# A change to a kernel

A Trainium2 kernel in raw Bass. Each change is traced through the code before it is run; then its result is given, and at the end why.

## The inputs

From the reference program:

~~~python
kernel_name = 'mk_seq_postln_d1_jaxref_r8_1f2560'
_drawn_inputs = setup_inputs
def setup_inputs(seed: int=0):
    np.random.seed(seed)
    _w = jnp.asarray
    def _L0_attn_setup():
        import jax, jax.numpy as jnp
        import numpy as np
        import math
        NUM_HEADS = 16
        key = jax.random.key(seed)
        ks = jax.random.split(key, 5)
        B, S, D = (2, 256, 256)
        scale = 1.0 / math.sqrt(D)
        return {'x': jax.random.normal(ks[0], (B, S, D), dtype=jnp.float32), 'Wq': jax.random.normal(ks[1], (D, D), dtype=jnp.float32) * scale, 'Wk': jax.random.normal(ks[2], (D, D), dtype=jnp.float32) * scale, 'Wv': jax.random.normal(ks[3], (D, D), dtype=jnp.float32) * scale, 'Wp': jax.random.normal(ks[4], (D, D), dtype=jnp.float32) * scale}
    _L0_attn_in = _L0_attn_setup()
    def _L0_ffn_setup():
        import jax, jax.numpy as jnp
        import numpy as np
        H, I, E, K = (256, 96, 8, 2)
        NUM_LOADED = 8
        key = jax.random.key(seed)
        ks = jax.random.split(key, 5)
        scale = 0.02
        return {'hidden_states': jax.random.normal(ks[0], (2, 128, H), dtype=jnp.float32), 'router_w': jax.random.normal(ks[1], (E, H), dtype=jnp.float32) * scale, 'gate_w': jax.random.normal(ks[2], (E, I, H), dtype=jnp.float32) * scale, 'up_w': jax.random.normal(ks[3], (E, I, H), dtype=jnp.float32) * scale, 'down_w': jax.random.normal(ks[4], (E, H, I), dtype=jnp.float32) * scale}
    _L0_ffn_in = _L0_ffn_setup()
    _d = {'L0_attn_x': _L0_attn_in['x'], 'L0_attn_Wq': _L0_attn_in['Wq'], 'L0_attn_Wk': _L0_attn_in['Wk'], 'L0_attn_Wv': _L0_attn_in['Wv'], 'L0_attn_Wp': _L0_attn_in['Wp'], 'L0_ffn_router_w': _L0_ffn_in['router_w'], 'L0_ffn_gate_w': _L0_ffn_in['gate_w'], 'L0_ffn_up_w': _L0_ffn_in['up_w'], 'L0_ffn_down_w': _L0_ffn_in['down_w']}
    _x0 = _d['L0_attn_x']
    _d['L0_attn_x'] = jax.random.normal(jax.random.fold_in(jax.random.key(seed), 1), (2, 512, 256), dtype=_x0.dtype)
    del _x0
    return _d
def setup_inputs(seed=0):
    import zlib
    import numpy as np
    out = dict(_drawn_inputs(seed))
    spreads = {}
    factors = {'L0_ffn_router_w': 8.0,
     'L0_ffn_gate_w': 7.777,
     'L0_ffn_up_w': 7.713,
     'L0_ffn_down_w': 7.692}
    for name, (base, spread) in spreads.items():
        noise = np.random.default_rng([zlib.crc32(name.encode()), seed]).standard_normal(out[name].shape)
        drawn = base * np.exp(spread * noise) if base else spread * noise
        out[name] = jnp.asarray(drawn.astype(out[name].dtype))
    for name, factor in factors.items():
        out[name] = (out[name] * factor).astype(out[name].dtype)
    return out
~~~

## The kernel

This version passes the check below. Parts that the changes do not touch are left out, as marked.

~~~python
from contextlib import ExitStack
import concourse.bass as bass
from concourse import mybir
F32 = mybir.dt.float32
F32R = mybir.dt.float32r
BF16 = mybir.dt.bfloat16
U32 = mybir.dt.uint32
ALU = mybir.AluOpType
ACT = mybir.ActivationFunctionType
AX = mybir.AxisListType
P = 128
B, S, D = 2, 512, 256
H, HD = 16, 16
KC = D // P
NT = S // P
QH = 4
NQ = H // QH
G = B * NQ
E, I = 8, 96
EI = E * I
FC = EI // P
EPS = 1e-5
SCALE = HD ** -0.5
MASKED = -1e30
PARTS = ((0, 1, 0), (2, 2, 3))
MAXROW = 96
SLOT = [0, 1, 2, 3, 0, 1, 2, 0]
SLOTS = 4
FILLS = [SLOT[:g + 1].count(SLOT[g]) for g in range(G)]
SEG = [0, 512, 896, 1152]
PTW = 1280
VW = 32
UNITS1 = [(3, [h]) for h in range(4)] + [(2, [h]) for h in range(4)] + [(1, [0, 1]), (1, [2, 3]), (0, [0, 1, 2, 3])]
UNITS2 = [(3 - t, hs) for t, hs in UNITS1]
NU = len(UNITS1)
MASK_MADE = 2
IDENT_MADE = 4
SLOT_MADE = [0, 6, 8, 10]
CONSTS = 12
WARM = 8
CONSTS_ALL = CONSTS + E + 7
MASK_AFTER = [4, 8, 10, 11]
LEAD = NU + 7
def chain(b):
    return [("OTR", b, 0), ("OTR", b, 1), ("Y", b, 0), ("Y", b, 1), ("LN1", b, 0), ("XT", b, 0), ("XT", b, 1),
            ("RL", b, 0), ("RT", b, 0), ("RC", b, 0)]
def make_plan():
    plan = [("PROJ", 0, n) for n in range(4)] + [("V", 0, 0)]
    projections = {2: ("V", 0, 1), 5: ("PROJ", 1, 0), 9: ("PROJ", 1, 1), 14: ("PROJ", 1, 2),
                   LEAD + 4: ("PROJ", 1, 3), LEAD + 12: ("V", 1, 0), LEAD + 16: ("V", 1, 1)}
    links = dict(zip([(5, 2), (5, 4), (5, 6), (5, 8), (6, 0), (6, 2), (6, 4), (6, 6), (6, 8), (7, 1)], chain(0)))
    experts = {(7, 4): ("GU", 0, 0)}
    for s in range(G * NU + LEAD):
        if s < G * NU:
            plan.append(("S1", s // NU, s % NU))
        if s in projections:
            plan.append(projections[s])
        if NU < s < (G + 1) * NU and s % NU in (1, 2):
            plan.append(("NM" if s % NU == 1 else "NL", s // NU - 1, 0))
        if s >= LEAD:
            g, u = divmod(s - LEAD, NU)
            plan.append(("S2", g, u))
            if g >= 1 and u in (2, 4, 6, 8):
                plan.append(("PV", g - 1, u // 2 - 1))
            if g >= 1 and u == 9:
                plan.append(("OC", g - 1, 0))
            if g >= 2 and u == 1:
                plan.append(("OT", g - 2, 0))
            if (g, u) in links:
                plan.append(links[g, u])
            if (g, u) in experts:
                plan.append(experts[g, u])
            if g in (3, 4, 5) and u in (1, 3, 5, 7):
                plan.append(("GH", 0, 4 * (g - 3) + u // 2))
            if g == 6 and u < FC:
                plan.append(("WH", 0, u))
    plan += [("SG", 0, 0), ("GU", 0, 1), ("SG", 0, 1), ("OT", G - 2, 0)] + [("PV", G - 1, j) for j in range(NT)]
    plan += [("OC", G - 1, 0), ("GU", 0, 2), ("SG", 0, 2)]
    links = [("OT", G - 1, 0)] + chain(1)
    n_links = {3: (1, 2), 4: (1, 1), 5: (1, 2), 6: (1, 0), 7: (1, 0), 8: (1, 0)}
    for n in range(3, B * FC + 3):
        back = ((n - 3) // FC, (n - 3) % FC)
        plan += [("CB", *back), ("HL", *back)]
        if n < B * FC:
            plan += [("GU", n // FC, n % FC), ("SG", n // FC, n % FC)]
        before, after = n_links.get(n, (0, 0))
        plan += [links.pop(0) for _ in range(before)]
        plan.append(("DN", *back))
        plan += [links.pop(0) for _ in range(after)]
        if back[1] == FC - 1:
            plan.append(("LN2", back[0], 0))
    assert not links
    return plan
PLAN = make_plan()
EARLY = {s: n for n, s in enumerate([s for s in PLAN[:PLAN.index(("S2", 0, 0))] if s[0] in ("PROJ", "V")])}
LATE = [s for s in PLAN if s[0] in ("PROJ", "V") and s not in EARLY]
EARLY_QK = sum(s[0] == "PROJ" for s in EARLY)
EARLY_V = len(EARLY) - EARLY_QK
MISC = {s: n for n, s in enumerate([s for s in PLAN if s in LATE or s[0] in ("NM", "OT", "OTR", "Y", "XT", "RL", "RT", "RC")])}
def layer_kernel(nc, xT_d, x_d, wqkv_d, wp_d, wr_d, wgu_d, wd_d, out_d):
    with ExitStack() as ctx:
        def sb(name, shape, dt=F32):
            return ctx.enter_context(nc.sbuf_tensor(name, shape, dt))
        def sem(name):
            return ctx.enter_context(nc.semaphore(name))
# ... lines 106 to 108 left out
        gu_raw = early[:, 0:KC * 2 * EI].rearrange("p (k n) -> p k n", k=KC)
        wp = sb("wp", [P, KC, D])
        wd_raw = sb("wd_raw", [P, FC, D])
# ... lines 112 to 115 left out
        gu_hi = qk[0][:, 0:3].rearrange("p a k n -> p (a k n)").rearrange("p (k n) -> p k n", k=KC)
        gu_lo = qk[1][:, 0:3].rearrange("p a k n -> p (a k n)").rearrange("p (k n) -> p k n", k=KC)
# ... lines 118 to 124 left out
        wd_hl = flat[1][:, 0:2 * FC * D].rearrange("p (a c n) -> p a c n", a=2, c=FC)
# ... lines 126 to 137 left out
        stats = sb("stats", [P, 2 * B * NT, 6])
        mv = sb("mv", [P, 2 * B * NT, 2])
        var_eps = sb("var_eps", [P, 2 * B * NT])
        rstd = sb("rstd", [P, 2 * B * NT])
# ... lines 142 to 144 left out
        top = sb("top", [P, NT, E])
        topi = sb("topi", [P, NT, E], U32)
        topf = sb("topf", [P, NT, 2])
        gap = sb("gap", [P, NT])
        th = sb("th", [P, NT])
        wsel = sb("wsel", [P, NT, 2])
        c1 = sb("c1", [P, NT, E])
        coef = sb("coef", [P, NT, E])
# ... lines 153 to 156 left out
        spread = attnT[0:2 * E].rearrange("p k n -> p (k n)")[:, 0:EI]
        spread_r = sb("spread_r", [2 * E, EI], F32R)
        iota_e = sb("iota_e", [P, E])
        minus_half = sb("minus_half", [P, 2])
        bank = [ctx.enter_context(nc.psum_tensor(f"bank{n}", [P, 512], F32)) for n in range(8)]
        s1_bank, s2_bank, pv_bank, misc = bank[0:3], [bank[3], bank[4], bank[6]], bank[5], bank[7]
        proj_bank = bank[3:6]
        ffn_bank, coef_bank, y_bank = bank[0:3], bank[6], bank[3:5]
        def gate_bank(n):
            return ffn_bank[2 * n % 3]
        def up_bank(n):
            return ffn_bank[(2 * n + 1) % 3]
        ld_xT = [sem(n) for n in ("ld_xT0_k0", "ld_xT0_k1", "ld_xT1")]
        ld_wp, ld_x, ld_wr, ld_gu, ld_wd = (sem(n) for n in ("ld_wp", "ld_x", "ld_wr", "ld_gu", "ld_wd"))
        ld_w = [sem(f"ld_w{n}") for n in "qkv"]
        consts = sem("consts")
# ... lines 173 to 191 left out
        m_read = sem("m_read")
# ... lines 193 to 195 left out
        stat_done = sem("stat_done")
        rstd_done = sem("rstd_done")
# ... lines 198 to 205 left out
        gu_hi_done = sem("gu_hi_done")
        gu_split = sem("gu_split")
        wd_hi_done = sem("wd_hi_done")
        wd_split = sem("wd_split")
# ... lines 210 to 220 left out
        def projected(eng, step):
            if step in EARLY:
                eng.wait_ge(proj, EARLY[step] + 1)
                return proj_bank[EARLY[step] % 3]
            eng.wait_ge(m_full, MISC[step] + 1)
            return misc
        block = ctx.enter_context(nc.Block())
        @block.sync
        def _(sp):
            for k in range(KC):
                sp.dma_start(xT[:, k, 0:S], xT_d[:, k, 0:S]).then_inc(ld_xT[k], 16)
            sp.dma_start(wqkv[:, 2], wqkv_d[:, 2]).then_inc(ld_w[2], 16)
            sp.dma_start(xT[:, :, S:2 * S], xT_d[:, :, S:2 * S]).then_inc(ld_xT[KC], 16)
            def fill(g):
                b, c, r = g // NQ, g % NQ // 2, 64 * (g % 2)
                if FILLS[g] > 1:
                    sp.wait_ge(s2, NU * (max(n for n in range(g) if SLOT[n] == SLOT[g]) + 1))
                elif g == 0:
                    sp.wait_ge(slot0_set, 3)
                else:
                    sp.wait_ge(consts, SLOT_MADE[g])
                for part in range(4):
                    sp.wait_ge(qk_lo if part % 2 else qk_hi, 4 * b + 2 * c + part // 2 + 1)
                    for n in range(3):
                        if PARTS[part // 2][n] == part:
                            sp.dma_start(stack[SLOT[g]][HD * n:HD * n + HD, part // 2, :, :].bitcast(F32),
                                         qk[b][r:r + 64, part, c, :].bitcast(F32)).then_inc(filled[SLOT[g]], 16)
            fill(0)
            fill(1)
            fill(2)
            fill(3)
            sp.dma_start(x[:, :, :], x_d).then_inc(ld_x, 16)
            sp.dma_start(wp[:, :, :], wp_d).then_inc(ld_wp, 16)
            sp.dma_start(wr_raw[:, :, :], wr_d).then_inc(ld_wr, 16)
            sp.dma_start(wd_raw[:, :, :], wd_d).then_inc(ld_wd, 16)
            for step, g, u in PLAN:
                if step in ("NM", "NL"):
                    n = 0 if step == "NM" else 1
                    sp.wait_ge((nm_hi, nm_lo)[n], g + 1)
                    sp.dma_start(stack[SLOT[g]][MAXROW + n:MAXROW + n + 1, 1, :, :].bitcast(F32),
                                 nm[n][:, :].bitcast(F32)).then_inc(nm_in[n], 16)
                    if step == "NL" and g == 2:
                        sp.wait_ge(m_full, MISC[LATE[-1]] + 1)
                        sp.dma_start(gu_raw, wgu_d).then_inc(ld_gu, 16)
                if step == "S2" and u == NU - 1:
                    for n in [n for n in range(g + 1, G) if SLOT[n] == SLOT[g]][0:1]:
                        fill(n)
                if step == "LN2":
                    for t in range(g * NT, g * NT + NT, 2):
                        sp.wait_ge(ln_done, (B * NT + t) // 2 + 1)
                        sp.dma_start(out_d[:, t:t + 2, :], x[:, t:t + 2, :]).then_inc(stored, 16)
            sp.wait_ge(stored, 16 * B * NT // 2)
        @block.gpsimd
        def _(pool):
            made = 0
            def make(ins):
                nonlocal made
                made += 1
                ins.then_inc(consts, 1)
                pool.wait_ge(consts, made)
# ... lines 281 to 303 left out
            make(nc.gpsimd.tensor_copy(spread_r[:, :], spread[:, :]))
            pool.wait_ge(ld_wr, 16)
            make(nc.gpsimd.tensor_copy(wr[:, :, 0:E], wr_raw[:, :, :]))
            make(nc.gpsimd.tensor_tensor(wr[:, :, E:2 * E], wr_raw[:, :, :], wr[:, :, 0:E].bitcast(F32), ALU.subtract))
            assert made == CONSTS_ALL
            own = 0
            def then(ins):
                nonlocal own
                own += 1
                ins.then_inc(pool_own, 1)
                pool.wait_ge(pool_own, own)
            for step, g, u in PLAN:
                if step == "S2" and u + 1 in MASK_AFTER:
                    j = MASK_AFTER.index(u + 1)
                    pool.wait_ge(exp_done, NU * g + u + 1)
                    v = pt[:, g % 2, :, SEG[j]:SEG[j] + P]
                    nc.gpsimd.affine_select(out=v, in_=v, compare_op=ALU.is_ge, fill=0.0, base=0,
                                            pattern=[[0, QH], [1, P]], channel_multiplier=-1).then_inc(masked, 1)
                    if g == 5 and j == 0:
                        for n in range(SLOTS):
                            pool.wait_ge(filled[n], 96 * SLOT.count(n))
                    for n in range(2 * j, 2 * j + 2) if g == 5 else range(8 + j, 9 + j) if g == 6 else ():
                        k, cols = n // 6, slice(n % 6 * 256, n % 6 * 256 + 256)
                        pool.wait_ge(gu_hi_done, n + 1)
                        nc.gpsimd.tensor_tensor(gu_lo[:, k, cols], gu_raw[:, k, cols], gu_hi[:, k, cols].bitcast(F32),
                                                ALU.subtract).then_inc(gu_split, 1)
                    for c in range(2 * j, 2 * j + 2) if g == G - 1 and j < FC // 2 else ():
                        pool.wait_ge(wd_hi_done, c + 1)
                        nc.gpsimd.tensor_tensor(wd_hl[:, 1, c, :], wd_raw[:, c, :], wd_hl[:, 0, c, :].bitcast(F32),
                                                ALU.subtract).then_inc(wd_split, 1)
                if step == "LN1" or step == "LN2":
                    first = NT * g if step == "LN1" else NT * (B + g)
                    for n in range(first, first + NT, 2):
                        pool.wait_ge(stat_done, n + 2)
                        then(nc.gpsimd.tensor_scalar(var_eps[:, n:n + 2], mv[:, n:n + 2, 1], EPS, None, ALU.add))
                        nc.gpsimd.tensor_tensor(rstd[:, n:n + 2], var_eps[:, n:n + 2], minus_half[:, :],
                                                ALU.pow).then_inc(rstd_done, 1)
        @block.scalar
        def _(act):
            act.dma_start(wqkv[:, 1], wqkv_d[:, 1]).then_inc(ld_w[1], 16)
            act.dma_start(wqkv[:, 0], wqkv_d[:, 0]).then_inc(ld_w[0], 16)
            for step, g, u in PLAN:
                if step == "PROJ":
                    src = projected(act, (step, g, u))
                    nc.scalar.copy(qk[g][:, 2 * (u % 2), u // 2, :], src[:, :]).then_inc(qk_hi, 1)
                elif step == "V":
                    src = projected(act, (step, g, u))
                    t = g * NT + 2 * u
                    nc.scalar.copy(vv[:, t:t + 2, :, 0:HD],
                                   src[:, :].rearrange("p (t h d) -> p t h d", t=2, h=H)).then_inc(v_done, 1)
                    if (step, g, u) in LATE:
                        act.wait_ge(v_done, 2 * g + u + 1)
                        act.sem_inc(m_read, 1)
                elif step == "GH":
                    if u == 0:
                        act.wait_ge(ld_gu, 16)
                        for n in range(SLOTS):
                            act.wait_ge(filled[n], 96 * SLOT[:NQ].count(n))
                    k, cols = u // 6, slice(u % 6 * 256, u % 6 * 256 + 256)
                    nc.scalar.copy(gu_hi[:, k, cols], gu_raw[:, k, cols]).then_inc(gu_hi_done, 1)
                elif step == "WH":
                    if u == 0:
                        act.wait_ge(ld_wd, 16)
                        act.wait_ge(s2, NU * 6)
                    nc.scalar.copy(wd_hl[:, 0, u, :], wd_raw[:, u, :]).then_inc(wd_hi_done, 1)
                elif step == "NM":
                    act.wait_ge(m_full, MISC[step, g, u] + 1)
                    if g >= 1:
                        act.wait_ge(nm_in[0], 16 * g)
                        act.wait_ge(nm_lo, g)
                    nc.scalar.mul(nm[0][:, :], misc[0:QH * NT, 0:P], -1.0).then_inc(nm_hi, 1)
                elif step == "S2":
                    j, heads = UNITS2[u]
                    w = S - P * j
                    n = NU * g + u
                    act.wait_ge(s2, n + 1)
                    if g >= 2 and u == 0:
                        act.wait_ge(pv, NT * (g - 1))
# ... lines 382 to 384 left out
                elif step == "OC":
                    act.wait_ge(pv, NT * (g + 1))
                    if g >= 2:
                        act.wait_ge(m_full, MISC["OT", g - 2, 0] + 1)
                    nc.scalar.copy(ot[:, g % 2, :], pv_bank[:, :]).then_inc(ot_copied, 1)
                elif step == "OTR":
                    act.wait_ge(m_full, MISC[step, g, u] + 1)
                    if g == 0 and u == 0:
                        act.wait_ge(consts, CONSTS_ALL)
                    nc.scalar.copy(attnT[:, u, :], misc[:, :]).then_inc(m_read, 1)
                elif step == "XT":
                    act.wait_ge(m_full, MISC[step, g, u] + 1)
                    nc.scalar.copy(x1T[:, 0, g, u, :], misc[:, :]).then_inc(x1T_hi, 1)
                elif step == "RL":
                    act.wait_ge(m_full, MISC[step, g, u] + 1)
                    nc.scalar.copy(lgT[:, :], misc[0:2 * E, :]).then_inc(m_read, 1)
                elif step == "RT":
                    act.wait_ge(gap_done, g + 1)
                    nc.scalar.activation(th[:, :], gap[:, :], ACT.Tanh, scale=0.5).then_inc(th_done, 1)
                elif step == "SG":
                    n = FC * g + u
                    act.wait_ge(gate, n + 1)
                    if n == 0:
                        act.wait_ge(gu_split, KC * 6)
                    if n >= 2:
                        act.wait_ge(gated_done, n - 1)
                    nc.scalar.activation(silu_g[:, n % 2, :], gate_bank(n)[:, :], ACT.Silu).then_inc(silu_done, 1)
                elif step == "CB":
                    n = FC * g + u
                    act.wait_ge(hid, n + 1)
                    if n >= 3:
                        act.wait_ge(down, 2 * (n - 2))
                    nc.scalar.copy(h_hl[:, n % 3, 0, :], hidden[:, n % 2, :]).then_inc(hid_hi, 1)
        @block.vector
        def _(dve):
            own = 0
            def then(ins):
                nonlocal own
                own += 1
                ins.then_inc(dve_own, 1)
                dve.wait_ge(dve_own, own)
            def norm_stats(n):
                then(nc.vector.bn_stats(stats[:, n, :], x[:, n % (B * NT), :]))
                nc.vector.bn_aggr(mv[:, n, :], stats[:, n, :]).then_inc(stat_done, 1)
            def norm_apply(n):
                dve.wait_ge(rstd_done, n // 2 + 1)
                for i in range(n, n + 2):
                    t = i % (B * NT)
                    last = nc.vector.tensor_scalar(x[:, t, :], x[:, t, :], mv[:, i, 0:1], rstd[:, i:i + 1],
                                                   ALU.subtract, ALU.mult)
                last.then_inc(ln_done, 1)
            nc.vector.memset(warm[:, :], 0.0).then_inc(warm_set, 1)
            for side in range(2):
                nc.vector.memset(stack[0][0:MAXROW, side].bitcast(F32), 0.0).then_inc(slot0_set, 1)
            nc.vector.memset(stack[0][MAXROW:MAXROW + 2, 0].bitcast(F32), 1.0).then_inc(slot0_set, 1)
            for step, g, u in PLAN:
                if step == "PROJ":
                    side = 2 * (u % 2)
                    src = projected(dve, (step, g, u))
                    dve.wait_ge(qk_hi, 4 * g + u + 1)
                    nc.vector.tensor_tensor(qk[g][:, side + 1, u // 2, :], src[:, :],
                                            qk[g][:, side, u // 2, :].bitcast(F32), ALU.subtract).then_inc(qk_lo, 1)
                    if (step, g, u) in LATE:
                        dve.wait_ge(qk_lo, 4 * g + u + 1)
                        dve.sem_inc(m_read, 1)
                elif step == "S1":
# ... lines 451 to 454 left out
                    if n == 0:
                        dve.wait_ge(consts, MASK_MADE)
                    for m, h in enumerate(heads):
                        scores = s1_bank[n % 3][:, m * w:m * w + w]
                        last = nc.vector.tensor_tensor_reduce(scores, scores, mask[:, S - w:S], 1.0, MASKED, ALU.add,
                                                              ALU.max, mx[:, g % 2, h, t:t + 1])
                    last.then_inc(s1_read, 1)
                elif step == "NL":
                    dve.wait_ge(nm_hi, g + 1)
                    if g >= 1:
                        dve.wait_ge(nm_in[1], 16 * g)
                    nc.vector.scalar_tensor_tensor(out=nm[1][:, :], in0=misc[0:QH * NT, 0:P], scalar=-1.0,
                                                   in1=nm[0][:, :].bitcast(F32), op0=ALU.mult,
                                                   op1=ALU.subtract).then_inc(nm_lo, 1)
                    dve.wait_ge(nm_lo, g + 1)
                    dve.sem_inc(m_read, 1)
                elif step == "OT":
                    m = misc[:, :].rearrange("p (t h c) -> p t h c", t=NT, h=QH)
                    dve.wait_ge(m_full, MISC[step, g, u] + 1)
                    if g == NQ:
                        dve.wait_ge(m_full, MISC["OTR", 0, 1] + 1)
                    then(nc.vector.reciprocal(rden[:, g % 2], m[:, :, :, HD]))
                    q = g % NQ
                    o = attn[:, :, q * 64:q * 64 + 64].rearrange("p t (h d) -> p t h d", h=QH)
                    nc.vector.tensor_tensor(o, m[:, :, :, 0:HD], rden[:, g % 2].unsqueeze(3).to_broadcast([P, NT, QH, HD]),
                                            ALU.mult).then_inc(attn_done, 1)
                    dve.wait_ge(attn_done, g + 1)
                    dve.sem_inc(m_read, 1)
                elif step == "Y":
                    dve.wait_ge(m_full, MISC[step, g, u] + 1)
                    if g == 0 and u == 0:
                        dve.wait_ge(ld_x, 16)
                    t = g * NT + 2 * u
                    own_x = x[:, t:t + 2, :].rearrange("p t n -> p (t n)")
                    nc.vector.tensor_tensor(own_x, misc[:, :], own_x, ALU.add).then_inc(m_read, 1)
                    dve.wait_ge(m_read, MISC[step, g, u] + 1)
                    norm_stats(t)
                    norm_stats(t + 1)
                elif step == "LN1":
                    norm_apply(NT * g)
                    norm_apply(NT * g + 2)
                elif step == "LN2":
                    for m in range(2):
                        dve.wait_ge(down, 2 * (FC * g + FC - 1) + m + 1)
                        t = g * NT + 2 * m
                        own_x = x[:, t:t + 2, :].rearrange("p t n -> p (t n)")
                        nc.vector.tensor_tensor(own_x, y_bank[m][:, :], own_x, ALU.add).then_inc(y_read, 1)
                        dve.wait_ge(y_read, 2 * g + m + 1)
                        norm_stats(B * NT + t)
                        norm_stats(B * NT + t + 1)
                    norm_apply(NT * (B + g))
                    norm_apply(NT * (B + g) + 2)
                elif step == "XT":
                    dve.wait_ge(x1T_hi, KC * g + u + 1)
                    nc.vector.tensor_tensor(x1T[:, 1, g, u, :], misc[:, :], x1T[:, 0, g, u, :].bitcast(F32),
                                            ALU.subtract).then_inc(x1T_done, 1)
                    dve.wait_ge(x1T_done, KC * g + u + 1)
                    dve.sem_inc(m_read, 1)
                elif step == "RT":
                    m = misc[:, 0:NT * 2 * E].rearrange("p (t n) -> p t n", t=NT)
                    dve.wait_ge(m_full, MISC[step, g, u] + 1)
                    then(nc.vector.tensor_copy(lg2[:, :, :], m[:, :, E:2 * E]))
                    nc.vector.tensor_tensor(lg[:, :, :], m[:, :, 0:E], lg2[:, :, :], ALU.add).then_inc(m_read, 1)
                    dve.wait_ge(m_read, MISC[step, g, u] + 1)
                    for t in range(NT):
                        last = nc.vector.max(top[:, t, :], lg[:, t, :])
# ... lines 521 to 523 left out
                    then(last)
                    then(nc.vector.tensor_copy(topf[:, :, :], topi[:, :, 0:2]))
                    nc.vector.tensor_tensor(gap[:, :], top[:, :, 0], top[:, :, 1], ALU.subtract).then_inc(gap_done, 1)
                    dve.wait_ge(th_done, g + 1)
                    nc.vector.tensor_scalar(wsel[:, :, 0], th[:, :], 0.5, 0.5, ALU.mult, ALU.add)
                    then(nc.vector.tensor_scalar(wsel[:, :, 1], th[:, :], -0.5, 0.5, ALU.mult, ALU.add))
                    if g == 0:
                        dve.wait_ge(consts, CONSTS_ALL)
                    for t in range(NT):
                        nc.vector.tensor_scalar(c1[:, t, :], iota_e[:, :], topf[:, t, 0:1], wsel[:, t, 0:1],
                                                ALU.is_equal, ALU.mult)
                        last = nc.vector.tensor_scalar(coef[:, t, :], iota_e[:, :], topf[:, t, 1:2], wsel[:, t, 1:2],
                                                       ALU.is_equal, ALU.mult)
                    then(last)
                    then(nc.vector.tensor_tensor(coef[:, :, :], coef[:, :, :], c1[:, :, :], ALU.add))
                    then(nc.vector.tensor_copy(coefhl[:, :, 0:E].bitcast(F32R), coef[:, :, :]))
                    nc.vector.tensor_tensor(coefhl[:, :, E:2 * E], coef[:, :, :], coefhl[:, :, 0:E],
                                            ALU.subtract).then_inc(coef_done, 1)
                elif step == "RC":
                    dve.wait_ge(m_full, MISC[step, g, u] + 1)
                    nc.vector.tensor_copy(coefT[:, g, :], misc[0:2 * E, :]).then_inc(coefT_done, 1)
                    dve.wait_ge(coefT_done, g + 1)
                    dve.sem_inc(m_read, 1)
                elif step == "SG":
# ... lines 548 to 552 left out
                    nc.vector.tensor_tensor(gated[:, n % 3, :], up_bank(n)[:, :], silu_g[:, n % 2, :],
                                            ALU.mult).then_inc(gated_done, 1)
                elif step == "CB":
                    n = FC * g + u
                    dve.wait_ge(coefs, n + 1)
                    dve.wait_ge(gated_done, n + 1)
                    nc.vector.tensor_tensor(hidden[:, n % 2, :], coef_bank[:, :], gated[:, n % 3, :],
                                            ALU.mult).then_inc(hid, 1)
                elif step == "HL":
                    n = FC * g + u
                    dve.wait_ge(hid_hi, n + 1)
                    nc.vector.tensor_tensor(h_hl[:, n % 3, 1, :], hidden[:, n % 2, :], h_hl[:, n % 3, 0, :].bitcast(F32),
                                            ALU.subtract).then_inc(hid_lo, 1)
        @block.tensor
        def _(pe):
            def misc_free(step):
                if MISC[step] >= 1:
                    pe.wait_ge(m_read, MISC[step])
            pe.wait_ge(warm_set, 1)
            for _ in range(WARM):
                nc.tensor.matmul(s1_bank[0][:, :], warm[:, 0:P], warm[:, :], start=True, stop=True)
            for step, g, u in PLAN:
                if step in ("PROJ", "V"):
                    if g == 0 and (step == "PROJ" and u < 2 or step == "V" and u == 0):
                        pe.wait_ge(ld_w[1 - u % 2 if step == "PROJ" else 2], 16)
                    if step == "PROJ" and g == 1 and u == 0:
                        pe.wait_ge(ld_xT[KC], 16)
                    if (step, g, u) in EARLY:
# ... lines 581 to 583 left out
                        if before and before[0][0] == "PROJ":
                            pe.wait_ge(qk_lo, 4 * before[0][1] + before[0][2] + 1)
                        elif before:
                            pe.wait_ge(v_done, 2 * before[0][1] + before[0][2] + 1)
                    else:
                        dst = misc
# ... lines 590 to 665 left out
                    last.then_inc(m_full, 1)
                elif step == "Y":
                    misc_free((step, g, u))
                    pe.wait_ge(ld_wp, 16)
                    for m in range(2):
                        t = 2 * u + m
                        for k in range(KC):
# ... lines 673 to 681 left out
                elif step == "RL":
                    misc_free((step, g, u))
                    pe.wait_ge(x1T_done, KC * (g + 1))
                    pe.wait_ge(consts, CONSTS_ALL)
                    for k in range(KC):
                        for part in (1, 0):
                            last = nc.tensor.matmul(misc[0:2 * E, :], wr[:, k, :], x1T[:, part, g, k, :],
                                                    start=(k == 0 and part == 1), stop=(k == KC - 1 and part == 0))
                    last.then_inc(m_full, 1)
                elif step == "RT":
                    misc_free((step, g, u))
                    for t in range(NT):
                        last = nc.tensor.transpose(misc[:, t * 2 * E:t * 2 * E + 2 * E], lgT[:, t * P:t * P + P],
                                                   ident[0:2 * E, 0:2 * E])
                    last.then_inc(m_full, 1)
# ... lines 697 to 702 left out
                elif step == "GU":
                    n = FC * g + u
                    if n == 0:
                        pe.wait_ge(gu_split, KC * 6)
                        pe.wait_ge(s1_read, NU * G)
                    if u == 0:
                        pe.wait_ge(x1T_done, KC * (g + 1))
# ... lines 710 to 746 left out
def kernel(L0_attn_x, L0_attn_Wq, L0_attn_Wk, L0_attn_Wv, L0_attn_Wp, L0_ffn_router_w, L0_ffn_gate_w, L0_ffn_up_w, L0_ffn_down_w):
# ... lines 748 to 750 left out
    def rows(a):
        return np.ascontiguousarray(a.reshape(-1, P, a.shape[1]).transpose(1, 0, 2))
    def by_group(w):
        return w.T.reshape(D, NQ, QH, HD).transpose(0, 1, 3, 2).reshape(D, D)
# ... lines 755 to 765 left out
    aps = [nc.dram_tensor(n + "_dram", a.shape, mybir.dt.from_np(a.dtype), kind="ExternalInput").ap() for n, a in arrays.items()]
    out = nc.dram_tensor("out_dram", [P, B * NT, D], F32, kind="ExternalOutput").ap()
# ... lines 768 to 771 left out
~~~

## The check

Each version is built for the chip and then run in the instruction-level simulator with its race detector on. The run must end, and the outputs must be finite and agree with the reference within bounds. A version can fail by a data race, a semaphore race, a deadlock, NaN or inf, wrong values, a read of memory that it has not written, or a refusal by the build. The simulator fills memory that was never written with NaN and refuses most reads of bytes that still belong to an earlier tile. The race detector takes semaphore waits and drains, with what follows from them, as order. Queue order serves between TensorE's matmuls and transposes, except in the row-tile case below; on another engine it does not order a compute instruction's write after an earlier compute instruction's read, whatever the distance. It also counts as data races, when nothing orders them, two engines on one PSUM bank and 32-partition quadrant, reads included; two matmuls from different row tiles of one tiling mode into one bank and quadrant; and two Pool instructions in which different Q7 cores both read or both write the same 16 partitions, the cores being counted from each operand's start partition. A wait on an engine's compute instruction covers its earlier compute instructions. Most reads of SBUF or PSUM bytes last written under another tensor's name are refused, padding included.

## Change 1, to the kernel above

~~~diff
--- before.py
+++ after.py
@@ -40,16 +40,17 @@
 WARM = 8
 CONSTS_ALL = CONSTS + E + 7
 MASK_AFTER = [4, 8, 10, 11]
+PIECES = KC * 2 * EI // D
 LEAD = NU + 7
 def chain(b):
-    return [("OTR", b, 0), ("OTR", b, 1), ("Y", b, 0), ("Y", b, 1), ("LN1", b, 0), ("XT", b, 0), ("XT", b, 1),
-            ("RL", b, 0), ("RT", b, 0), ("RC", b, 0)]
+    return [("OTR", b, 0), ("OTR", b, 1), ("Y", b, 0), ("Y", b, 1), ("RS", b, 0), ("LN1", b, 0), ("XT", b, 0), ("XT", b, 1),
+            ("RL", b, 0), ("RT", b, 0), ("RW", b, 0), ("RC", b, 0)]
 def make_plan():
     plan = [("PROJ", 0, n) for n in range(4)] + [("V", 0, 0)]
     projections = {2: ("V", 0, 1), 5: ("PROJ", 1, 0), 9: ("PROJ", 1, 1), 14: ("PROJ", 1, 2),
                    LEAD + 4: ("PROJ", 1, 3), LEAD + 12: ("V", 1, 0), LEAD + 16: ("V", 1, 1)}
-    links = dict(zip([(5, 2), (5, 4), (5, 6), (5, 8), (6, 0), (6, 2), (6, 4), (6, 6), (6, 8), (7, 1)], chain(0)))
-    experts = {(7, 4): ("GU", 0, 0)}
+    links = dict(zip([(5, 2), (5, 3), (5, 5), (5, 7), (5, 8), (6, 0), (6, 2), (6, 3), (6, 5), (6, 6), (6, 8), (7, 0)], chain(0)))
+    split_from, first_expert = (5, 8), (7, 2)
     for s in range(G * NU + LEAD):
         if s < G * NU:
             plan.append(("S1", s // NU, s % NU))
@@ -68,23 +69,29 @@
                 plan.append(("OT", g - 2, 0))
             if (g, u) in links:
                 plan.append(links[g, u])
-            if (g, u) in experts:
-                plan.append(experts[g, u])
+            if (g, u) == first_expert:
+                plan.append(("GU", 0, 0))
             if g in (3, 4, 5) and u in (1, 3, 5, 7):
                 plan.append(("GH", 0, 4 * (g - 3) + u // 2))
+            if 0 <= s - LEAD - NU * split_from[0] - split_from[1] < PIECES:
+                plan.append(("GL", 0, s - LEAD - NU * split_from[0] - split_from[1]))
             if g == 6 and u < FC:
                 plan.append(("WH", 0, u))
-    plan += [("SG", 0, 0), ("GU", 0, 1), ("SG", 0, 1), ("OT", G - 2, 0)] + [("PV", G - 1, j) for j in range(NT)]
-    plan += [("OC", G - 1, 0), ("GU", 0, 2), ("SG", 0, 2)]
-    links = [("OT", G - 1, 0)] + chain(1)
-    n_links = {3: (1, 2), 4: (1, 1), 5: (1, 2), 6: (1, 0), 7: (1, 0), 8: (1, 0)}
+            if g == 7 and u in range(1, FC + 1):
+                plan.append(("WL", 0, u - 1))
+    plan += [("SG", 0, 0), ("OT", G - 2, 0), ("GU", 0, 1), ("SG", 0, 1)] + [("PV", G - 1, j) for j in range(NT)]
+    plan += [("OC", G - 1, 0), ("CB", 0, 0), ("HL", 0, 0), ("GU", 0, 2), ("SG", 0, 2), ("OT", G - 1, 0)]
+    links = chain(1)
+    n_links = {3: (1, 1, 1), 4: (1, 2, 0), 5: (1, 1, 1), 6: (0, 1, 1), 7: (0, 1, 0)}
     for n in range(3, B * FC + 3):
-        back = ((n - 3) // FC, (n - 3) % FC)
-        plan += [("CB", *back), ("HL", *back)]
+        before, middle, after = n_links.get(n, (0, 0, 0))
+        for m in range(n - 2, min(n - 1, B * FC)):
+            plan += [("CB", m // FC, m % FC), ("HL", m // FC, m % FC)]
+        plan += [links.pop(0) for _ in range(before)]
         if n < B * FC:
             plan += [("GU", n // FC, n % FC), ("SG", n // FC, n % FC)]
-        before, after = n_links.get(n, (0, 0))
-        plan += [links.pop(0) for _ in range(before)]
+        plan += [links.pop(0) for _ in range(middle)]
+        back = ((n - 3) // FC, (n - 3) % FC)
         plan.append(("DN", *back))
         plan += [links.pop(0) for _ in range(after)]
         if back[1] == FC - 1:
@@ -157,11 +164,13 @@
         spread = attnT[0:2 * E].rearrange("p k n -> p (k n)")[:, 0:EI]
         spread_r = sb("spread_r", [2 * E, EI], F32R)
         iota_e = sb("iota_e", [P, E])
-        minus_half = sb("minus_half", [P, 2])
+        minus_half = sb("minus_half", [P, NT])
         bank = [ctx.enter_context(nc.psum_tensor(f"bank{n}", [P, 512], F32)) for n in range(8)]
-        s1_bank, s2_bank, pv_bank, misc = bank[0:3], [bank[3], bank[4], bank[6]], bank[5], bank[7]
+        s1_bank, s2_bank, pv_bank = bank[0:3], [bank[3], bank[4], bank[6]], bank[5]
         proj_bank = bank[3:6]
         ffn_bank, coef_bank, y_bank = bank[0:3], bank[6], bank[3:5]
+        def misc_bank(step):
+            return bank[5] if step in chain(1) and (MISC[step] - MISC["OTR", 1, 0]) % 2 else bank[7]
         def gate_bank(n):
             return ffn_bank[2 * n % 3]
         def up_bank(n):
@@ -223,7 +232,7 @@
                 eng.wait_ge(proj, EARLY[step] + 1)
                 return proj_bank[EARLY[step] % 3]
             eng.wait_ge(m_full, MISC[step] + 1)
-            return misc
+            return misc_bank(step)
         block = ctx.enter_context(nc.Block())
         @block.sync
         def _(sp):
@@ -319,30 +328,33 @@
                     v = pt[:, g % 2, :, SEG[j]:SEG[j] + P]
                     nc.gpsimd.affine_select(out=v, in_=v, compare_op=ALU.is_ge, fill=0.0, base=0,
                                             pattern=[[0, QH], [1, P]], channel_multiplier=-1).then_inc(masked, 1)
-                    if g == 5 and j == 0:
+                if step == "GL":
+                    if u == 0:
                         for n in range(SLOTS):
                             pool.wait_ge(filled[n], 96 * SLOT.count(n))
-                    for n in range(2 * j, 2 * j + 2) if g == 5 else range(8 + j, 9 + j) if g == 6 else ():
-                        k, cols = n // 6, slice(n % 6 * 256, n % 6 * 256 + 256)
-                        pool.wait_ge(gu_hi_done, n + 1)
-                        nc.gpsimd.tensor_tensor(gu_lo[:, k, cols], gu_raw[:, k, cols], gu_hi[:, k, cols].bitcast(F32),
-                                                ALU.subtract).then_inc(gu_split, 1)
-                    for c in range(2 * j, 2 * j + 2) if g == G - 1 and j < FC // 2 else ():
-                        pool.wait_ge(wd_hi_done, c + 1)
-                        nc.gpsimd.tensor_tensor(wd_hl[:, 1, c, :], wd_raw[:, c, :], wd_hl[:, 0, c, :].bitcast(F32),
-                                                ALU.subtract).then_inc(wd_split, 1)
-                if step == "LN1" or step == "LN2":
-                    first = NT * g if step == "LN1" else NT * (B + g)
-                    for n in range(first, first + NT, 2):
-                        pool.wait_ge(stat_done, n + 2)
-                        then(nc.gpsimd.tensor_scalar(var_eps[:, n:n + 2], mv[:, n:n + 2, 1], EPS, None, ALU.add))
-                        nc.gpsimd.tensor_tensor(rstd[:, n:n + 2], var_eps[:, n:n + 2], minus_half[:, :],
-                                                ALU.pow).then_inc(rstd_done, 1)
+                    k, cols = u // 6, slice(u % 6 * D, u % 6 * D + D)
+                    pool.wait_ge(gu_hi_done, u + 1)
+                    nc.gpsimd.tensor_tensor(gu_lo[:, k, cols], gu_raw[:, k, cols], gu_hi[:, k, cols].bitcast(F32),
+                                            ALU.subtract).then_inc(gu_split, 1)
+                if step == "WL":
+                    pool.wait_ge(wd_hi_done, u + 1)
+                    nc.gpsimd.tensor_tensor(wd_hl[:, 1, u, :], wd_raw[:, u, :], wd_hl[:, 0, u, :].bitcast(F32),
+                                            ALU.subtract).then_inc(wd_split, 1)
+                if step == "RS" or step == "LN2":
+                    first = NT * g if step == "RS" else NT * (B + g)
+                    step_n = NT if step == "RS" else 2
+                    for n in range(first, first + NT, step_n):
+                        m = n + step_n
+                        pool.wait_ge(stat_done, m)
+                        then(nc.gpsimd.tensor_scalar(var_eps[:, n:m], mv[:, n:m, 1], EPS, None, ALU.add))
+                        nc.gpsimd.tensor_tensor(rstd[:, n:m], var_eps[:, n:m], minus_half[:, 0:step_n],
+                                                ALU.pow).then_inc(rstd_done, step_n // 2)
         @block.scalar
         def _(act):
             act.dma_start(wqkv[:, 1], wqkv_d[:, 1]).then_inc(ld_w[1], 16)
             act.dma_start(wqkv[:, 0], wqkv_d[:, 0]).then_inc(ld_w[0], 16)
             for step, g, u in PLAN:
+                misc = misc_bank((step, g, u)) if (step, g, u) in MISC else None
                 if step == "PROJ":
                     src = projected(act, (step, g, u))
                     nc.scalar.copy(qk[g][:, 2 * (u % 2), u // 2, :], src[:, :]).then_inc(qk_hi, 1)
@@ -359,7 +371,7 @@
                         act.wait_ge(ld_gu, 16)
                         for n in range(SLOTS):
                             act.wait_ge(filled[n], 96 * SLOT[:NQ].count(n))
-                    k, cols = u // 6, slice(u % 6 * 256, u % 6 * 256 + 256)
+                    k, cols = u // 6, slice(u % 6 * D, u % 6 * D + D)
                     nc.scalar.copy(gu_hi[:, k, cols], gu_raw[:, k, cols]).then_inc(gu_hi_done, 1)
                 elif step == "WH":
                     if u == 0:
@@ -398,14 +410,14 @@
                 elif step == "RL":
                     act.wait_ge(m_full, MISC[step, g, u] + 1)
                     nc.scalar.copy(lgT[:, :], misc[0:2 * E, :]).then_inc(m_read, 1)
-                elif step == "RT":
+                elif step == "RW":
                     act.wait_ge(gap_done, g + 1)
                     nc.scalar.activation(th[:, :], gap[:, :], ACT.Tanh, scale=0.5).then_inc(th_done, 1)
                 elif step == "SG":
                     n = FC * g + u
                     act.wait_ge(gate, n + 1)
                     if n == 0:
-                        act.wait_ge(gu_split, KC * 6)
+                        act.wait_ge(gu_split, PIECES)
                     if n >= 2:
                         act.wait_ge(gated_done, n - 1)
                     nc.scalar.activation(silu_g[:, n % 2, :], gate_bank(n)[:, :], ACT.Silu).then_inc(silu_done, 1)
@@ -438,6 +450,7 @@
                 nc.vector.memset(stack[0][0:MAXROW, side].bitcast(F32), 0.0).then_inc(slot0_set, 1)
             nc.vector.memset(stack[0][MAXROW:MAXROW + 2, 0].bitcast(F32), 1.0).then_inc(slot0_set, 1)
             for step, g, u in PLAN:
+                misc = misc_bank((step, g, u)) if (step, g, u) in MISC else None
                 if step == "PROJ":
                     side = 2 * (u % 2)
                     src = projected(dve, (step, g, u))
@@ -460,6 +473,7 @@
                                                               ALU.max, mx[:, g % 2, h, t:t + 1])
                     last.then_inc(s1_read, 1)
                 elif step == "NL":
+                    misc = misc_bank(("NM", g, u))
                     dve.wait_ge(nm_hi, g + 1)
                     if g >= 1:
                         dve.wait_ge(nm_in[1], 16 * g)
@@ -524,6 +538,7 @@
                     then(last)
                     then(nc.vector.tensor_copy(topf[:, :, :], topi[:, :, 0:2]))
                     nc.vector.tensor_tensor(gap[:, :], top[:, :, 0], top[:, :, 1], ALU.subtract).then_inc(gap_done, 1)
+                elif step == "RW":
                     dve.wait_ge(th_done, g + 1)
                     nc.vector.tensor_scalar(wsel[:, :, 0], th[:, :], 0.5, 0.5, ALU.mult, ALU.add)
                     then(nc.vector.tensor_scalar(wsel[:, :, 1], th[:, :], -0.5, 0.5, ALU.mult, ALU.add))
@@ -566,12 +581,15 @@
         @block.tensor
         def _(pe):
             def misc_free(step):
-                if MISC[step] >= 1:
+                if step in chain(1) and step != ("OTR", 1, 0):
+                    pe.wait_ge(m_read, MISC[step] - 1)
+                elif MISC[step] >= 1:
                     pe.wait_ge(m_read, MISC[step])
             pe.wait_ge(warm_set, 1)
             for _ in range(WARM):
                 nc.tensor.matmul(s1_bank[0][:, :], warm[:, 0:P], warm[:, :], start=True, stop=True)
             for step, g, u in PLAN:
+                misc = misc_bank((step, g, u)) if (step, g, u) in MISC else None
                 if step in ("PROJ", "V"):
                     if g == 0 and (step == "PROJ" and u < 2 or step == "V" and u == 0):
                         pe.wait_ge(ld_w[1 - u % 2 if step == "PROJ" else 2], 16)
@@ -666,6 +684,7 @@
                     last.then_inc(m_full, 1)
                 elif step == "Y":
                     misc_free((step, g, u))
+                    pe.wait_ge(m_read, MISC["OTR", g, 1] + 1)
                     pe.wait_ge(ld_wp, 16)
                     for m in range(2):
                         t = 2 * u + m
@@ -690,6 +709,7 @@
                     last.then_inc(m_full, 1)
                 elif step == "RT":
                     misc_free((step, g, u))
+                    pe.wait_ge(m_read, MISC["RL", g, 0] + 1)
                     for t in range(NT):
                         last = nc.tensor.transpose(misc[:, t * 2 * E:t * 2 * E + 2 * E], lgT[:, t * P:t * P + P],
                                                    ident[0:2 * E, 0:2 * E])
@@ -703,7 +723,7 @@
                 elif step == "GU":
                     n = FC * g + u
                     if n == 0:
-                        pe.wait_ge(gu_split, KC * 6)
+                        pe.wait_ge(gu_split, PIECES)
                         pe.wait_ge(s1_read, NU * G)
                     if u == 0:
                         pe.wait_ge(x1T_done, KC * (g + 1))
~~~

### Trace

1. Inventory of the hunks.
- Constants and plan: `PIECES` = 2*2*768/256 = 12. `RS` and `RW` join `chain`. Links, `GL`, `WL`, `CB` and `HL` move.
- Tensors: `minus_half` is [P, 4]. `misc_bank` picks bank 5 or bank 7 in chain(1).
- Pool: `GL` and `WL` take the splits (`gu_split`, `wd_split`). `RS` computes four `rstd` columns and adds 2 to `rstd_done`.
- ACT: `misc` per step, tanh under `RW`, wait on `PIECES`.
- DVE: `misc` per step, `RW` half split off `RT`.
- PE: `misc_free` waits one less in chain(1). `Y` and `RT` gain a wait on `m_read`.

2. Links run by hand. Batch 0 has 12 slots for 12 links: OTR at (5,2) and (5,3), Y at (5,5) and (5,7), RS (5,8), LN1 (6,0), XT (6,2) and (6,3), RL (6,5), RT (6,6), RW (6,8), RC (7,0). OT(3) is at (5,1), before OTR, so attn is complete. Batch 1 takes 3+3+3+2+1 = 12 links, so `assert not links` holds.

3. Are the splits late or stuck? `GL` runs from (5,8) for 12 places, to (6,8). `GH` ends at (5,7), so piece 11 exists. The first `GL` waits for all `filled`; fill(7) is issued after S2(4,10). `GU` 0 at (7,2) waits for 12. `WL` at (7,1..6) follows `WH` at (6,0..5) and waits `wd_hi_done` per piece. Each Pool wait points to earlier plan steps, so no cycle shows here.

4. RS counts. For g = 0, n = 0 and m = 4: the wait is `stat_done` 4, `rstd_done` becomes 2, and DVE waits 1 and 2. For g = 1 the value becomes 4 and the waits are 3 and 4. LN2(0) takes n = 8 and 10, giving 5 and 6. `minus_half[:, 0:4]` fits; its memset is left out. The increment is 2 on a compute instruction. The Trainium skill's overview says compute semaphores increment by 1; whether a 2 is refused is not shown, so this remains a small build risk.

5. CB moved ahead. At n the step is CB(n-2), and before the loop CB(0). CB(3) is at n = 5 and ACT waits `down` 2, from DN(0) at n = 3. CB(11) is at n = 13 and waits `down` 18, from DN(8) at n = 11. At n = 14 the range is empty. Is `hidden[:, n % 2]` overwritten too soon? CB(2) on DVE waits `coefs`. If PE issues that matmul at CB(2), it follows DN(0), which needs the split of hidden 0. The PE lines for CB and DN are left out, so this closes only as far as printed lines go. `gated[:, n % 3]`: SG(3) follows CB(0) and CB(1); its DVE waits are left out.

6. RW split. `gap_done` precedes tanh, and DVE waits `th_done` before `wsel`. `topf` is completed through `then`. RC(1) at n = 7 precedes CB(6) at n = 8, so the coefficients of batch 1 exist in time.

7. Banks in chain(1). Offsets: OTR0 0 (bank 7), OTR1 1 (bank 5), Y0 2 (7), Y1 3 (5), XT0 4 (7), XT1 5 (5), RL 6 (7), RT 7 (5), RC 8 (7). Is bank 5 free of PV at OTR1? `OC` copies it before OT(7), and OTR0 waits for OT(7)'s read in full. `y_bank` is banks 3 and 4, and `coef_bank` is bank 6, so neither meets bank 5.

8. Who increments `m_read`? OTR and RL: ACT. Y, XT, RT, RC: DVE. Before the change, step k waited for k, so all increments were serial. Now two may be open, so each crossing between engines needs a look.
- OTR1 (ACT) to Y0 (DVE): `pe.wait_ge(m_read, MISC["OTR", g, 1] + 1)` orders it.
- Y1 to XT0: both DVE, and XT follows LN1.
- RL (ACT) to RT (DVE): the added wait on RL orders it.
- RT to RC: both DVE.

9. The crossing XT1 (DVE) to RL (ACT). Let k = `MISC["RL",1,0]`. PE at RL waits `m_read` k-1, which XT0's increment meets, and `x1T_done` 4. That value comes from DVE's subtraction in XT1. After it DVE runs `dve.wait_ge(x1T_done, ...)` and then `dve.sem_inc(m_read, 1)`. PE is released by the same `x1T_done` 4, so RL's matmuls, `m_full` and ACT's `.then_inc(m_read, 1)` proceed with nothing that waits for that `sem_inc`. The two increments, to k and k+1, are unordered.

10. Does a wait see the ambiguity? PE at RT first runs `misc_free`, with `MISC[RT] - 1` = k. Either XT1's increment or RL's can bring the semaphore to k. Only the next wait, for k+1, needs both. Does something on PE between RL and RT order the DVE increment? The plan there is CB(4), HL(4), GU(6), SG(6). GU(6) printed waits are `x1T_done` 4, already met. DVE issues CB(4) after XT1, so a PE wait on `hid` 5 would close it. PE's coefficient matmul for 4 needs bank 6 free, which is `hid` 4, and CB(3) stands before XT1 on DVE. The deciding PE lines are left out; the printed ones show no order.

11. Is data harmed as well? RL writes bank 7, last read by XT0, which k-1 covers since both XT increments are DVE's. RT writes bank 5 after k+1 and after `x1T_done` 4. RC writes bank 7 after RL's read. Data stay ordered and the values right, so the fault would be in the semaphore alone.

12. The `projected`, `NL` and PE uses of `misc` resolve to bank 7 for all steps outside chain(1), since the tuples are in `MISC`. `NL` sets its own from `NM`.

13. Weighing. Data paths, counts and plan order close on the printed lines. What stays open is the wait at k in `misc_free` for RT, which increments of two engines can meet, regardless of timing. That would be a semaphore race, so that is the forecast. A pass would need an unseen PE wait between RL and RT, or tolerance because the k+1 wait follows at once. The increment by 2 ranks behind it.

Verdict before the run: it fails with a semaphore race (chance of passing: 45 in 100).

### Result

The version deadlocked.

~~~text
DeadlockException: Deadlock detected!
simulate(): machine quiescent with 12 timeline(s) still parked — deadlock:
  Core 0: PE waits for ACT, ACT waits for PE.
  Core 0: PE is stuck at I-1972 (EventSemaphore, just before kernel.py:692): m_read (Sem135) is 15 and must be >= 16. ACT I-642 (TensorCopy, kernel.py:412) would add 1, but comes 25 instructions after I-600, where ACT is stuck; 21 more instructions would add to it.
  Core 0: ACT is stuck at I-600 (Activation, kernel.py:394): s2 (Sem129) is 61 and must be >= 62. PE I-1980 (Matmult, kernel.py:656) would add 1, but comes 6 instructions after I-1972, where PE is stuck; 26 more instructions would add to it.
  Core 0: DVE is stuck at I-1048 (EventSemaphore, just before kernel.py:503): m_full (Sem134) is 16 and must be >= 17. PE I-1976 (Matmult, kernel.py:692) would add 1, but comes 4 instructions after I-1972, wh
~~~

## Trying a fix

PE waits for `m_read` 16 and holds 15; DVE, in a line cut short, waits for `m_full` 17. Thirteen `MISC` steps precede OTR(0,0), so OTR is 13 and 14. The new link (5, 5) falls on s = 78, where `NM` 6 comes first: NM is 15, Y(0,0) 16. `misc_free` for Y needs NM's read, but DVE gives it in `NL` 6 at s = 79, behind its own wait for Y. ACT starves for S2(5,6). Y must leave the gap between NM and NL; (5, 4) keeps the early chain. RL at (6, 5) sits in such a gap too, but DVE has no RL branch, so it reaches NL. The semaphore race of steps 9 and 10 remains: RL must also wait for XT1's increment.

~~~diff
--- before.py
+++ after.py
@@ -50,5 +50,5 @@
     projections = {2: ("V", 0, 1), 5: ("PROJ", 1, 0), 9: ("PROJ", 1, 1), 14: ("PROJ", 1, 2),
                    LEAD + 4: ("PROJ", 1, 3), LEAD + 12: ("V", 1, 0), LEAD + 16: ("V", 1, 1)}
-    links = dict(zip([(5, 2), (5, 3), (5, 5), (5, 7), (5, 8), (6, 0), (6, 2), (6, 3), (6, 5), (6, 6), (6, 8), (7, 0)], chain(0)))
+    links = dict(zip([(5, 2), (5, 3), (5, 4), (5, 7), (5, 8), (6, 0), (6, 2), (6, 3), (6, 5), (6, 6), (6, 8), (7, 0)], chain(0)))
     split_from, first_expert = (5, 8), (7, 2)
     for s in range(G * NU + LEAD):
@@ -582,5 +582,5 @@
         def _(pe):
             def misc_free(step):
-                if step in chain(1) and step != ("OTR", 1, 0):
+                if step in chain(1) and step not in (("OTR", 1, 0), ("RL", 1, 0)):
                     pe.wait_ge(m_read, MISC[step] - 1)
                 elif MISC[step] >= 1:
~~~

At (5, 4), s = 77, Y(0,0) takes index 15 and needs only OTR's reads; `NM` 6 then waits for Y's increment, which DVE gives before `NL` 6. RL(1,0) waits for both XT increments, which DVE issues earlier, so no cycle arises and ACT's increment follows DVE's. The main risk is in the tail, which the deadlock hid: CB runs one place earlier there, and the PE and DVE waits on its buffers are left out. Chance of passing: 77 in 100.

The patched version passed the check.

The run confirms that the deadlock is gone; the patched version was not run on a chip. Moving Y cures it and keeps the change, and (5, 6), after `NL` 6, would serve too. The `RL` wait, not proven alone, gives up RL's start before XT1's increment. In the forecast, "PE and DVE waits on its buffers are left out" is partly false: `CB` and `HL` on DVE print `coefs`, `gated_done` and `hid_hi`. PE's `NM` lines are left out, so the forecast's claim that `NM` 6 waits for Y's increment is inferred from the other `MISC` steps.

## Why change 1 failed

The rule comes from the code: each engine runs its stream in order, so a wait is hopeless when its increment stands behind an instruction that needs what the waiter issues only after that wait. Before the change the first Y stood at `(5, 6)`, in the same trip as NL(6), which was appended first. A chip would hang too: the Trainium skill's page on debugging hangs names an unsatisfiable set of semaphore waits as a usual cause. Chip: not run.

The trace in hindsight. Step 2 fell short. It listed "Y at (5,5) and (5,7)" and checked the link count and OT(3), but not what else uses the `misc` bank among the links. Writing the `MISC` steps and `NL` out in plan order for s = 74 to 80 would have shown an NM, a Y and then the NL with its `dve.sem_inc(m_read, 1)`. Step 12 looked at NL for its bank, not its place. Step 3 searched Pool's waits for a cycle but not DVE's against PE's. Step 13's claim that plan order closes was therefore false.

The semaphore race of steps 9 and 10 was not reported by the run that deadlocked. An increment that a wait did not count races when it can bring the semaphore to the awaited value in place of a counted one and is ordered neither after the wait nor after the increments counted; on the printed lines RL's is ordered after neither RT's wait nor XT1's increment. Steps 10 and 13 looked for a PE wait between RL and RT to close this; the printed lines show none. The patched version makes RL wait for XT1's increment, and its pass does not show whether the race would have been reported without that line. The increment by 2 that step 4 held open was not refused.

To carry over. When a schedule change moves steps that share one bank and one counting semaphore, list that bank's users in plan order, including steps whose release is a separate later entry. For each, check that the engine making the release does not first wait for the next user.
